# A change to a kernel

A Trainium2 kernel in Tile. Each change is traced through the code before it is run; then its result is given, and at the end why.

## The inputs

From the reference program:

~~~python
kernel_name = 'mk_macaron_d2_jaxref_r4_8c5c6d'
~~~

The reference program's inputs, by name, type and shape:

~~~text
L0_attn_x: float32 [8, 512, 256]
L0_attn_wq: float32 [256, 256]
L0_attn_wk: float32 [256, 256]
L0_attn_wv: float32 [256, 256]
L0_attn_in_proj_w: float32 [768, 256]
L0_attn_in_proj_b: float32 [768]
L0_attn_out_w: float32 [256, 256]
L0_attn_out_b: float32 [256]
L0_ffn_Wg: float32 [256, 8]
L0_ffn_W1: float32 [8, 256, 1024]
L0_ffn_b1: float32 [8, 1024]
L0_ffn_W2: float32 [8, 1024, 256]
L0_ffn_b2: float32 [8, 256]
L1_attn_w_q: float32 [16, 256, 64]
L1_attn_w_k: float32 [16, 256, 64]
L1_attn_w_v: float32 [16, 256, 64]
L1_attn_w_o: float32 [1024, 256]
L1_ffn_gate_w: float32 [16, 256]
L1_ffn_w1: float32 [16, 256, 128]
L1_ffn_w2: float32 [16, 128, 256]
L1_ffn_w3: float32 [16, 256, 128]
L1_ffn_ws1: float32 [256, 256]
L1_ffn_ws2: float32 [256, 256]
L1_ffn_ws3: float32 [256, 256]
~~~

## The kernel

This version passes the check below. Parts that the changes do not touch are left out, as marked.

~~~python
from contextlib import ExitStack
import numpy as np
import concourse.bass as bass
import concourse.tile as tile
from concourse import mybir
from concourse.masks import make_identity
F32 = mybir.dt.float32
BF16 = mybir.dt.bfloat16
I32 = mybir.dt.int32
AF = mybir.ActivationFunctionType
ALU = mybir.AluOpType
AX = mybir.AxisListType
# ... lines 13 to 19 left out
TT = NT // P
DC = D // P
QT = S // P
# ... lines 23 to 25 left out
ST = K0 // P
# ... lines 27 to 39 left out
class Kernel:
# ... lines 41 to 46 left out
        self.late = self.wide = None
# ... lines 48 to 73 left out
        self.same = const.tile([P, P], F32, name="same")
# ... lines 75 to 84 left out
        self.before = const.tile([P, P], F32, name="before")
# ... lines 86 to 90 left out
    def clear(self, zero, part, parts):
        a, b = SLOTS * part // parts, SLOTS * (part + 1) // parts
        for rows in (self.slots_d, self.ys_d):
            rows = rows.rearrange("(j p) d -> p j d", p=P)
            self.nc.sync.dma_start(out=rows[:, a:b, :], in_=bc(zero, 1, b - a))
# ... lines 96 to 124 left out
    def ln_apply(self, stats, g, xn, xnT, psum, tag, bufs):
        nc = self.nc
        mv, rstd = stats
        for i in range(QT):
            t = g * QT + i
            nc.vector.tensor_scalar(
                xn[:, i, :], self.x[:, t, :], mv[:, t, 0:1], rstd[:, t : t + 1],
                ALU.subtract, ALU.mult,
            )
        for c in range(DC):
            tp = psum.tile([P, CH], F32, name="tp", tag=tag, bufs=bufs)
            for i in range(QT):
                nc.tensor.transpose(tp[:, i * P : i * P + P], xn[:, i, c * P : c * P + P], self.ident)
            self.evict(xnT[:, c, :], tp, c)
    def evict(self, out, in_, n):
        if n % 2:
            self.nc.scalar.copy(out, in_)
        else:
            self.nc.vector.tensor_copy(out, in_)
    def ffn0(self, n, beside):
        with ExitStack() as ctx:
            E = mybir.EngineType
            with self.tc.manual_schedule(engines={E.PE, E.DVE, E.Activation, E.Pool}):
                self._ffn0(ctx, n, beside)
    def _ffn0(self, ctx, n, beside):
        nc, tc, w = self.nc, self.tc, self.w
        pool = ctx.enter_context(tc.tile_pool(name=f"f0_{n}", bufs=1))
        work = ctx.enter_context(tc.tile_pool(name=f"f0w_{n}", bufs=2))
        psum = ctx.enter_context(tc.tile_pool(name=f"f0p_{n}", bufs=2, space=PSUM))
# ... lines 154 to 159 left out
        J = TT // 2
# ... lines 161 to 170 left out
        lg = psum.tile([P, TT, E0], F32, name="lg", tag="rt", bufs=1)
        stats = mv, rstd = self.ln_tiles(pool)
        xns, xnTs = {}, {}
        def rows(g):
            xn = xns[g] = work.tile([P, QT, D], F32, name="xn", bufs=3)
            for i in range(QT):
                t = g * QT + i
                (nc.vector, nc.gpsimd)[i % 2].tensor_scalar(
                    xn[:, i, :], self.x[:, t, :], mv[:, t, 0:1], rstd[:, t : t + 1], ALU.subtract, ALU.mult
                )
            nc.sync.dma_start(out=xn_rows[:, g * QT : g * QT + QT, 0:D], in_=xn)
        def columns(g):
            xnT = xnTs[g] = work.tile([P, DC, CH], F32, name="xnT", bufs=2)
            for c in range(DC):
                tp = psum.tile([P, CH], F32, name="tp", tag="tp")
                for i in range(QT):
                    nc.tensor.transpose(tp[:, i * P : i * P + P], xns[g][:, i, c * P : c * P + P], self.ident)
                nc.scalar.copy(xnT[:, c, :], tp)
        def logits(g):
            for i in range(QT):
                for c in range(DC):
                    nc.tensor.matmul(
                        lg[:, g * QT + i, :], lhsT=xnTs[g][:, c, i * P : i * P + P], rhs=wg[:, c, :],
                        start=(c == 0), stop=(c == DC - 1),
                    )
# ... lines 196 to 205 left out
        for g in range(TT // QT):
            if g % 2 == 0 and g < 6:
                self.ln_range(pool, stats, (g // 2 + 1) * 8, 8)
            rows(g)
            columns(g)
            if g > 0:
                logits(g - 1)
        wts = weights(0)
        sigmoid(0, 24)
        logits(TT // QT - 1)
# ... lines 216 to 240 left out
            at = work.tile([P, 1], F32, name="at", bufs=4)
# ... lines 242 to 253 left out
                at = work.tile([P, 1], F32, name="at", bufs=4)
# ... lines 255 to 259 left out
        at = search(high, lower_bits)
# ... lines 261 to 263 left out
        at = search(vals, lambda: None)
# ... lines 265 to 273 left out
        more = psum.tile([P, 2], F32, name="more", tag="psI", bufs=1)
        total(more[:, 0:1], self.same, sums[:, 0:1])
        total(more[:, 1:2], self.before, sums[:, 1:2])
# ... lines 277 to 279 left out
        nc.vector.tensor_copy(lim, more[:, 1:2])
        nc.vector.tensor_scalar(lim, more[:, 0:1], lim[:, 0:1], -1.0, ALU.add, ALU.mult)
# ... lines 282 to 305 left out
        def indices(e):
# ... lines 307 to 311 left out
            two = work.tile([P, 2, J, 2 * ST], BF16, name="two")
            nc.vector.tensor_tensor(two[:, :, :, 0:ST], hot, bc(self.bands, 3, ST), ALU.mult)
            nc.vector.tensor_scalar(two[:, :, :, ST:], hot, self.lanes[:, 0:1], None, ALU.mult)
            ps = psum.tile([P, 2 * ST], F32, name="psI", tag="psI", bufs=1)
            for k in range(4):
# ... lines 317 to 321 left out
                for i in range(8):
                    nc.tensor.matmul(
                        ps, lhsT=hot_lo[:, i, :], rhs=two[:, c, j0 + i, :],
# ... lines 325 to 388 left out
        for e in range(E0):
# ... lines 390 to 393 left out
            if e == E0 // 2:
                beside()
# ... lines 396 to 405 left out
    def reload(self, groups):
        rows = self.acc_d.rearrange("(t p) d -> p t d", p=P)
        for g in groups:
            ts = slice(g * QT, g * QT + QT)
            self.nc.sync.dma_start(out=self.x[:, ts, :], in_=rows[:, ts, :])
    def attn0_weights(self, pool):
        nc, w = self.nc, self.w
        def load(name, cols):
            t = pool.tile([P, DC, cols], F32, name=f"{name}_sb")
            nc.sync.dma_start(out=t, in_=w[name].rearrange("(c p) o -> p c o", p=P))
            return t
        first = [load(x, D) for x in ("wqT", "wkT", "wvT")]
# ... lines 418 to 421 left out
        second = [load(x, D) for x in ("wqiT", "wkiT")]
# ... lines 423 to 428 left out
    def _attn0(self, ctx, weights):
        nc, tc, w = self.nc, self.tc, self.w
        pool = ctx.enter_context(tc.tile_pool(name="a0", bufs=1))
        work = ctx.enter_context(tc.tile_pool(name="a0w", bufs=2))
        psum = ctx.enter_context(tc.tile_pool(name="a0p", bufs=1, space=PSUM))
# ... lines 434 to 485 left out
        def based(b):
            rows = self.x[:, b * QT : b * QT + QT, :]
            nc.gpsimd.tensor_tensor(rows, rows, bc(bo, 1, QT), ALU.add)
        def normal(b):
            def run():
                mv, rstd = stats
                st = seq[b] = {}
                xn = st["xn"] = work.tile([P, QT, D], F32, name="xn", bufs=1)
                st["xnT"] = work.tile([P, DC, CH], F32, name="xnT")
                for i in range(QT):
                    t = b * QT + i
                    nc.vector.tensor_scalar(
                        xn[:, i, :], self.x[:, t, :], mv[:, t, 0:1], rstd[:, t : t + 1],
                        ALU.subtract, ALU.mult,
                    )
                if b > 1:
                    based(b)
            return run
        def turned(b, c):
            def run():
                st = seq[b]
                tp = bank("tp")
                for i in range(QT):
                    nc.tensor.transpose(
                        tp[:, i * P : i * P + P], st["xn"][:, i, c * P : c * P + P], self.ident
                    )
                nc.scalar.copy(st["xnT"][:, c, :], tp)
            return run
        def rope(b, n, c):
            def run():
# ... lines 516 to 523 left out
                nc.scalar.copy(raw, pp)
                engine = nc.vector if b == 0 and n == 0 else nc.gpsimd
                if engine is nc.vector:
# ... lines 527 to 539 left out
            return run
        def value(b, i):
            def run():
                st = seq[b]
                if i == 0:
                    st["v"] = work.tile([P, QT, H0, 32], F32, name="v")
                    nc.gpsimd.memset(st["v"][:, :, :, HD0:], 1.0)
                pp = bank("pv")[:, :D]
                for k in range(DC):
                    nc.tensor.matmul(
                        pp, lhsT=st["rope", 2][:, k, i * P : i * P + P], rhs=wvi[:, k, :],
                        start=(k == 0), stop=(k == DC - 1),
                    )
                nc.scalar.copy(st["v"][:, i, :, :HD0], pp.rearrange("p (h d) -> p h d", h=H0))
            return run
        def sides(b, m, a):
            def run():
                st = seq[b]
                pq = bank("pq")
                for k in range(DC):
                    nc.tensor.matmul(
                        pq, lhsT=second[a][:, k, m * P : m * P + P], rhs=st["rope", a][:, k, :],
                        start=(k == 0), stop=(k == DC - 1),
                    )
                t = work.tile([P, CH], F32, name=f"qk{a}", bufs=1)
                nc.scalar.activation(
                    t, pq, AF.Identity, bias=bqk[:, a, m : m + 1], scale=(1.0 / HD0**0.5, 1.0)[a]
                )
                for u in range(2):
                    n = NC * b + 2 * m + u
                    ch = chunk.setdefault(n, {})
                    to = ch[a] = wide[n % 6][a]
                    for h in range(4):
                        nc.sync.dma_start(
                            out=to[32 * h : 32 * h + HD0, :],
                            in_=t[(4 * u + h) * HD0 : (4 * u + h + 1) * HD0, :],
                        )
            return run
        def side(b, i):
            def run():
                o = seq[b]["o"]
                tp = psum.tile([P, DC, P], F32, name="tpo", tag="m", bufs=1)
                for c in range(DC):
                    nc.tensor.transpose(tp[:, c, :], o[:, i, c * P : c * P + P], self.ident)
                oT = seq[b]["oT", i] = work.tile([P, DC, P], F32, name="oT")
                nc.scalar.copy(oT, tp)
            return run
        def out(b, i):
            def run():
                t = b * QT + i
                yp = psum.tile([P, D], F32, name="yp", tag="m", bufs=1)
                for c in range(DC):
                    nc.tensor.matmul(
                        yp, lhsT=seq[b]["oT", i][:, c, :], rhs=wo[:, c, :], start=(c == 0), stop=(c == DC - 1)
                    )
                nc.vector.tensor_tensor(self.x[:, t, :], self.x[:, t, :], yp, ALU.add)
            return run
# ... lines 597 to 616 left out
        def lower(n):
            if n >= N:
                return None
            def run():
                tp = psum.tile([P, CH], F32, name="tpm", tag="m", bufs=1)
                for qt in range(QT):
                    nc.tensor.transpose(
                        tp[:, qt * P : qt * P + P], tops[n % 3][:, qt].rearrange("p h d -> p (h d)"), self.ident
                    )
                q = chunk[n][2] = work.tile([P, CH], F32, name="qm")
                nc.vector.tensor_tensor(q, chunk[n][0], tp, ALU.subtract)
            return run
# ... lines 629 to 644 left out
        def products(n, kt):
# ... lines 646 to 655 left out
            if kt == QT - 1:
                zs = ch["zs"] = work.tile([P, CH], F32, name="zs")
                nc.scalar.copy(zs, ch["z"])
        def divide(n):
            if n < 0:
                return None
            def run():
                b, c = divmod(n, NC)
                if c == 0:
                    seq[b]["o"] = work.tile([P, QT, D], F32, name="o")
                tp = psum.tile([P, CH], F32, name="tpz", tag="m", bufs=1)
                for qt in range(QT):
                    nc.tensor.transpose(
                        tp[:, qt * P : qt * P + P], chunk[n]["zs"][:, qt * P : qt * P + P], self.ident
                    )
                tz = work.tile([P, QT, 4, 32], F32, name="tz", bufs=1)
                nc.scalar.copy(tz.rearrange("p q h d -> p (q h d)"), tp)
                rec = work.tile([P, QT, 4], F32, name="rec", bufs=3)
                nc.vector.reciprocal(rec, tz[:, :, :, HD0])
                nc.gpsimd.tensor_tensor(
                    seq[b]["o"][:, :, 4 * c * HD0 : 4 * (c + 1) * HD0].rearrange("p q (h d) -> p q h d", h=4),
                    tz[:, :, :, :HD0], bc(rec, 3, HD0), ALU.mult,
                )
            return run
# ... lines 680 to 707 left out
        def do(*units):
            for unit in units:
                if unit is not None:
                    unit()
        E = mybir.EngineType
        with tc.manual_schedule(engines={E.PE, E.DVE, E.Activation}):
# ... lines 714 to 734 left out
            for g in range(G):
                n, kt = divmod(g, QT)
                b, half = divmod(g // 8, 2)
                if g % 8 == 0:
                    units = (first_half, second_half)[half](b)
# ... lines 740 to 747 left out
                one, two = units[g % 8]
# ... lines 749 to 751 left out
                do(one)
# ... lines 753 to 759 left out
                do(two)
# ... lines 761 to 764 left out
    def attn1_weights(self, got):
        w = self.w
        if got is None:
# ... lines 768 to 773 left out
    def attn1(self, weights, beside, after):
        with ExitStack() as ctx:
            self._attn1(ctx, weights, beside, after)
    def _attn1(self, ctx, weights, beside, after):
        nc, tc, w = self.nc, self.tc, self.w
        pool = ctx.enter_context(tc.tile_pool(name="a1", bufs=1, reuse_waits="tile"))
        work = ctx.enter_context(tc.tile_pool(name="a1w", bufs=2, reuse_waits="tile"))
        psum = ctx.enter_context(tc.tile_pool(name="a1p", bufs=1, space=PSUM, reuse_waits="tile"))
# ... lines 782 to 787 left out
        def prepare(b):
            st = seq[b] = {"z": []}
            def norm(c):
                def run():
                    mv, rstd = stats
                    if c == 0:
                        if b in (0, 3, 5):
                            self.ln_range(pool, stats, b * QT, {0: 3, 3: 2, 5: 3}[b] * QT)
                        st["xn"] = work.tile([P, QT, D], F32, name="xn", bufs=1)
                        st["xnT"] = work.tile([P, DC, CH], F32, name="xnT")
                        for i in range(QT):
                            t = b * QT + i
                            nc.vector.tensor_scalar(
                                st["xn"][:, i, :], self.x[:, t, :], mv[:, t, 0:1], rstd[:, t : t + 1],
                                ALU.subtract, ALU.mult,
                            )
                        rows = self.x[:, b * QT : b * QT + QT, :]
                        nc.gpsimd.tensor_tensor(rows, rows, st["xn"], ALU.add)
                    tp = psum.tile([P, CH], F32, name="tpn", tag="m", bufs=3)
                    for i in range(QT):
                        nc.tensor.transpose(
                            tp[:, i * P : i * P + P], st["xn"][:, i, c * P : c * P + P], self.ident
                        )
                    self.evict(st["xnT"][:, c, :], tp, c)
                return run
            def value(i, h):
                def run():
                    if i == 0:
                        st["v", h] = work.tile([P, QT, CH], F32, name="v", bufs=3)
                    pp = psum.tile([P, CH], F32, name="pv", tag="m", bufs=3)
                    for k in range(DC):
                        nc.tensor.matmul(
                            pp, lhsT=st["xnT"][:, k, i * P : i * P + P], rhs=wv[:, k, h * CH : h * CH + CH],
                            start=(k == 0), stop=(k == DC - 1),
                        )
                    nc.vector.tensor_copy(st["v", h][:, i, :], pp)
                return run
# ... lines 825 to 827 left out
        def heads(n):
            b, c = divmod(n, NC)
            ch = chunk[n] = {}
            def side(a):
                def run():
                    pp = psum.tile([P, CH], F32, name="pq", tag="m", bufs=3)
                    for k in range(DC):
                        nc.tensor.matmul(
                            pp, lhsT=(wq, wk)[a][:, k, c * P : c * P + P], rhs=seq[b]["xnT"][:, k, :],
                            start=(k == 0), stop=(k == DC - 1),
                        )
                    t = ch[a] = work.tile([P, CH], F32, name=f"qk{a}", bufs=3)
                    if a == 0:
                        nc.scalar.mul(t, pp, 1.0 / DK1**0.5)
                    else:
                        nc.vector.tensor_copy(t, pp)
                return run
# ... lines 845 to 879 left out
        def products(n):
            b, c = divmod(n, NC)
            ch = chunk[n]
            def run():
                zp = psum.tile([P, CH], F32, name="zp", tag="z", bufs=1)
                for k in range(QT):
                    for j in range(2):
                        h, at = divmod((2 * c + j) * DK1, CH)
                        nc.tensor.matmul(
                            zp[DK1 * j : DK1 * j + DK1, :], lhsT=seq[b]["v", h][:, k, at : at + DK1],
                            rhs=ch["eT"][:, j, k, :], start=(k == 0), stop=(k == QT - 1),
                        )
                rec = work.tile([P, QT, 2], F32, name="rec", bufs=3)
                nc.vector.reciprocal(rec, ch["sums"])
                wide = work.tile([P, QT, 2, DK1], F32, name="wide", bufs=1)
                nc.gpsimd.tensor_copy(wide, bc(rec, 3, DK1))
                ch["wide"], ch["zp"] = wide, zp
            def scale():
# ... lines 898 to 903 left out
                nc.scalar.copy(rs, rp)
# ... lines 905 to 907 left out
            return [run, scale]
        def project(b):
            def out(i):
                def run():
                    t = b * QT + i
                    yp = psum.tile([P, D], F32, name="yp", tag="m", bufs=3)
                    for c in range(NC):
                        nc.tensor.matmul(
                            yp, lhsT=seq[b]["z"][c][:, i * P : i * P + P], rhs=wo[:, c, :],
                            start=(c == 0), stop=(c == NC - 1),
                        )
                    nc.vector.tensor_tensor(self.x[:, t, :], self.x[:, t, :], yp, ALU.add)
                return run
# ... lines 921 to 926 left out
        steps = after.routing(0, front.lg, front.pool, row_psum, lambda: None)
        groups = after.parts[0] // QT
        def ahead(n):
            i = n - (NC * groups + 2)
            if i == 0:
                front.stats()
            elif 1 <= i <= groups:
                return front.units(i - 1, row_psum)
            elif groups < i:
                advance(steps, 6)
            return []
        with tc.manual_schedule(engines={mybir.EngineType.PE, mybir.EngineType.Pool}):
            for piece in prepare(0) + heads(0) + heads(1):
# ... lines 940 to 942 left out
            coming = prepare(1)
            for n in range(N):
                b, c = divmod(n, NC)
                if c == 0:
                    coming = prepare(b + 1) if b + 1 < B else []
# ... lines 948 to 953 left out
                for half in range(2):
# ... lines 955 to 959 left out
                    if half == 0 and n > 0:
                        for _ in range(min(TOPK, len(beside))):
                            beside.pop(0)(behind)
                    t = 2 * n + half - 2 * N + after.parts[0]
# ... lines 964 to 980 left out
    def topk(self, pool, vals, n, k, hots):
# ... lines 982 to 985 left out
        for r in range(k):
            m = pool.tile([P, T], F32, name="m", bufs=2)
            nc.vector.tensor_reduce(m, left, AX.X, ALU.max)
            yield
# ... lines 990 to 992 left out
            yield
# ... lines 994 to 996 left out
            yield
            if r < k - 1:
                nc.vector.scalar_tensor_tensor(left, hots[:, r], -2.0, left, ALU.mult, ALU.add)
class Grouped:
    def __init__(self, k, n, parts):
        self.k, self.n, self.parts = k, n, parts
        last = len(parts) - 1
        self.base = [sum(parts[:h]) for h in range(last + 2)]
# ... lines 1005 to 1008 left out
        self.closed = [0] + [sum(h <= g for h, _ in order) for g in range(last)]
# ... lines 1010 to 1015 left out
        self.groups = []
        for at, (h, j) in enumerate(order):
            g = self.groups[-1] if self.groups else None
            if g and g[0] == h and g[1] + g[2] == j and g[2] < 4 and at not in self.ready:
                g[2] += 1
            else:
                self.groups.append([h, j, 1])
        late = k.late
        self.slot = late.tile([P, TOPK, TT], I32, name="slot", bufs=2)
# ... lines 1025 to 1027 left out
        self.rest = late.tile([P, E1], F32, name="rest")
        self.ends = late.tile([P, 2], F32, name="ends")
        self.ended = late.tile([P, 2, len(parts)], F32, name=f"ended{len(parts)}")
        self.stats = k.ln_tiles(late)
        self.sent, self.of_part = [], [[] for _ in parts]
        self.got, self.y = [], {}
        self.stored = []
    def rows(self, engine, out, t):
        mv, rstd = self.stats
        engine.tensor_scalar(
            out, self.k.x[:, t, :], mv[:, t, 0:1], rstd[:, t : t + 1], ALU.subtract, ALU.mult
        )
    def send(self, h, t, row):
        nc, tc = self.k.nc, self.k.tc
        at = self.base[h] + t
        for r in range(TOPK):
# ... lines 1044 to 1048 left out
            before = self.sent[-4:-3]
# ... lines 1050 to 1052 left out
            tc.declare_no_dep(inst, group=f"read{self.n}", reason="rows of other tiles")
            tc.add_to_no_dep_group(f"slots{self.n}", inst)
            self.sent.append(inst)
            self.of_part[h].append(inst)
    def routing(self, h, lg, pool, row_psum, then):
        k, nc = self.k, self.k.nc
        HT = self.parts[h]
# ... lines 1060 to 1068 left out
        yield
# ... lines 1070 to 1074 left out
        yield from k.topk(pool, best, N_GROUPS, TOPK_GROUPS, gh)
        nc.vector.tensor_tensor(gh[:, 0], gh[:, 0], gh[:, 1], ALU.add)
        masked = pool.tile([P, HT, E1], F32, name="masked")
        nc.vector.tensor_tensor(
            masked.rearrange("p t (g j) -> p (t g) j", g=N_GROUPS), grouped,
            bc(gh[:, 0].rearrange("p t g -> p (t g)"), 2, GS), ALU.mult,
        )
        yield
        hots = pool.tile([P, TOPK, HT, E1], F32, name="hots")
        yield from k.topk(pool, masked, E1, TOPK, hots)
        chosen = pool.tile([P, E1, HT], F32, name="chosen")
        view = chosen.rearrange("p e t -> p t e")
        nc.vector.tensor_tensor(view, hots[:, 0], hots[:, 1], ALU.add)
        nc.vector.tensor_tensor(view, view, hots[:, 2], ALU.add)
        yield
        nc.vector.tensor_tensor(view, view, hots[:, 3], ALU.add)
        flat = "p e t -> p (e t)"
        carry = pool.tile([P, E1, HT], F32, name="masked")
        nc.vector.memset(carry, 1.0)
        nc.vector.memset(carry[:, :, 0:1], 0.0)
        yield
        yield
        pb = row_psum(E1 * HT)
        nc.tensor.matmul(pb, lhsT=k.ones, rhs=chosen.rearrange(flat), start=True, stop=True)
        at = pool.tile([P, E1, HT], F32, name=f"left{E1}")
        nc.vector.tensor_tensor_scan(at.rearrange(flat), carry.rearrange(flat), pb, 0.0, ALU.mult, ALU.add)
        count = pool.tile([P, E1], I32, name="count")
        nc.vector.tensor_copy(count, at[:, :, HT - 1])
        nc.vector.tensor_tensor(at.rearrange(flat), at.rearrange(flat), pb, ALU.subtract)
        pa = row_psum(E1 * HT)
        nc.tensor.matmul(pa, lhsT=k.tri, rhs=chosen.rearrange(flat), start=True, stop=True)
        def small(name, dtype=F32, cols=E1):
            return pool.tile([P, cols], dtype, name=name)
        over_i, over, tiles = small("over_i", I32), small("over"), small("tiles")
        nc.vector.tensor_scalar(over_i, count, P - 1, None, ALU.bitwise_and)
# ... lines 1110 to 1115 stand in the diff
        nc.vector.tensor_tensor_scan(full, k.ones[:, 0:E1], tiles, first, ALU.mult, ALU.add)
        begin, limit, jump = small("begin"), small("limit"), small("jump")
        nc.vector.tensor_tensor(begin, full, tiles, ALU.subtract)
        nc.vector.tensor_scalar(begin, begin, float(P), None, ALU.mult)
        nc.vector.tensor_scalar(limit, tiles, float(P), None, ALU.mult)
        if h == 0:
            nc.vector.scalar_tensor_tensor(jump, k.iota[:, 0:E1], -1.0, full, ALU.mult, ALU.subtract)
            nc.vector.tensor_scalar(jump, jump, float(SLOTS - 1), float(P), ALU.add, ALU.mult)
# ... lines 1124 to 1130 stand in the diff
            limit, jump, more, other = small("limit2"), small("jump2"), small("more"), small("other")
            nc.vector.tensor_tensor(limit, jumps[0][0], self.free, ALU.add)
            nc.vector.tensor_tensor(more, over, self.free, ALU.is_ge)
            nc.vector.tensor_tensor_scan(other, k.ones[:, 0:E1], more, self.ends[:, 1:2], ALU.mult, ALU.add)
            nc.vector.scalar_tensor_tensor(jump, other, -1.0, self.rest, ALU.mult, ALU.subtract)
            nc.vector.tensor_scalar(jump, jump, float(SLOTS - 1), float(P), ALU.add, ALU.mult)
            jumps.append((limit, jump))
            yield
        beyond = [pool.tile([P, E1, HT], F32, name=x) for x in ("masked", "score2")[: len(jumps)]]
        for b, (limit, jump) in zip(beyond, jumps):
            nc.vector.tensor_tensor(b, at, bc(limit, 2, HT), ALU.is_ge)
            nc.vector.tensor_tensor(b, b, bc(jump, 2, HT), ALU.mult)
        yield
        nc.vector.tensor_tensor(at, at, bc(begin, 2, HT), ALU.add)
        for b in beyond:
            nc.vector.tensor_tensor(at, at, b, ALU.add)
        yield
        ts = slice(self.base[h], self.base[h + 1])
        where = pool.tile([P, TOPK, HT], F32, name="where")
        for r in range(0, TOPK, 2):
            pick = pool.tile([P, 2, HT, E1], F32, name="pick")
            nc.vector.tensor_tensor(
                pick, hots[:, r : r + 2], bc(at.rearrange("p e t -> p t e"), 1, 2), ALU.mult
            )
            nc.vector.tensor_reduce(where[:, r : r + 2], pick, AX.X, ALU.add)
        nc.vector.tensor_copy(self.slot[:, :, ts], where)
        then()
        yield
        past = small("past")
        nc.vector.tensor_scalar(
            past, full, k.lanes[:, 0:1], None, ALU.is_le, ALU.add, accum_out=self.ended[:, 0, h : h + 1]
        )
        last = h == len(self.parts) - 1
# ... lines 1164 to 1169 left out
        elif last or len(self.parts) > 1:
# ... lines 1171 to 1174 left out
        yield
        yield
        yield
        row = row_psum(P)
        nc.tensor.matmul(row[0:1, :], lhsT=number, rhs=k.ident, start=True, stop=True)
        tiles = slice(self.closed[h], P if last else self.closed[h + 1])
# ... lines 1181 to 1183 left out
        yield
        if not last:
# ... lines 1186 to 1190 left out
            else:
                nc.vector.tensor_copy(self.ends[:, 1:2], other[:, E1 - 1 :])
                nc.vector.tensor_scalar(jump, jump, 1.0 / P, 1.0, ALU.mult, ALU.add)
                nc.vector.tensor_tensor(jump, jump, more, ALU.mult)
                nc.vector.tensor_tensor(self.rest, self.rest, jump, ALU.add)
                nc.vector.scalar_tensor_tensor(self.free, more, float(P), self.free, ALU.mult, ALU.add)
                nc.vector.tensor_tensor(self.free, self.free, over, ALU.subtract)
            yield
        nc.vector.tensor_tensor(hots, hots, bc(score, 1, TOPK), ALU.mult)
        yield
# ... lines 1201 to 1203 left out
    def gather(self, t, r):
# ... lines 1205 to 1216 left out
        for store, tiles in self.stored:
# ... lines 1218 to 1220 left out
        tc.declare_no_dep(inst, group=f"stored{self.n}", keep=keep, reason="rows of other tiles")
        tc.add_to_no_dep_group(f"got{self.n}", inst)
        self.got.append(inst)
    def add(self, t, r, behind=None):
# ... lines 1225 to 1228 left out
        if behind is not None:
            self.k.tc.add_manual_dep(inst, behind.name, ORDER, reason="its rows may be late")
    def collect(self, then=None):
        def step(t, r):
            def run(behind=None):
                if t >= 2:
                    self.add(t - 2, r, behind)
                    if then is not None and r == TOPK - 1:
                        then(t - 2)
                if t < TT:
                    self.gather(t, r)
            return run
        return [step(t, r) for t in range(TT + 2) for r in range(TOPK)]
    def enter(self, ctx):
# ... lines 1243 to 1245 left out
        self.work = ctx.enter_context(tc.tile_pool(name=f"f1w_{n}", bufs=2, reuse_waits="tile"))
        self.route = ctx.enter_context(tc.tile_pool(name=f"f1r_{n}", bufs=1, reuse_waits="tile"))
        self.psum = ctx.enter_context(tc.tile_pool(name=f"f1p_{n}", bufs=1, space=PSUM, reuse_waits="tile"))
        self.xn = k.wide.tile([P, TT, D], F32, name="wide")
        self.xnT, self.acts, self.lg = {}, {}, {}
# ... lines 1251 to 1271 left out
                out=self.w13[:, es, :, INTER:], in_=w["w3"][es].rearrange("e (c p) i -> p e c i", p=P)
            )
            nc.sync.dma_start(out=self.w2[:, es], in_=w["w2"][es].rearrange("e p d -> p e d"))
    def normal(self, g):
        for t in range(g * QT, g * QT + QT):
            self.rows(self.k.nc.vector, self.xn[:, t, :], t)
    def columns(self, g):
        nc = self.k.nc
        self.xnT[g] = self.pool.tile([P, DC, CH], F32, name="xnT", bufs=5)
        for c in range(DC):
            tp = self.psum.tile([P, CH], F32, name="tp", tag="x", bufs=2)
            for i in range(QT):
                nc.tensor.transpose(
                    tp[:, i * P : i * P + P], self.xn[:, g * QT + i, c * P : c * P + P], self.k.ident
                )
            nc.scalar.copy(self.xnT[g][:, c, :], tp)
    def logits(self, g):
        lg = self.row_psum(QT * E1).rearrange("p (t e) -> p t e", e=E1)
        for i in range(QT):
            for c in range(DC):
                self.k.nc.tensor.matmul(
                    lg[:, i, :], lhsT=self.xnT[g][:, c, i * P : i * P + P], rhs=self.gw[:, c, :],
                    start=(c == 0), stop=(c == DC - 1),
                )
        h = sum(g * QT >= b for b in self.base[1:-1])
        if h not in self.lg:
            self.lg[h] = self.route.tile([P, self.parts[h], E1], F32, name="lg", bufs=2)
        at = g * QT - self.base[h]
        self.k.nc.vector.tensor_copy(self.lg[h][:, at : at + QT, :], lg)
    def prepare(self, h):
        k = self.k
        a, b = self.base[h], self.base[h + 1]
        for t in range(a, b, 2):
            k.ln_moments(self.route, self.stats, t, 2)
# ... lines 1306 to 1320 stand in the diff
                self.send(h, t, self.xn[:, self.base[h] + t, :])
        return self.routing(h, self.lg[h], self.route, self.row_psum, send)
    def row_psum(self, cols):
        t = self.psum.tile([P, CH], F32, name="pp", tag="lg", bufs=1)
        return t[:, :cols]
    def shared(self, g):
        nc, x = self.k.nc, self.k.x
        SC = SHARED // P
        def hidden(s):
            hs = []
            def pe():
                for wt in (self.ws1, self.ws3):
                    hp = self.psum.tile([P, CH], F32, name="hp", tag="h", bufs=2)
                    for c in range(DC):
                        nc.tensor.matmul(
                            hp, lhsT=wt[:, c, s * P : s * P + P], rhs=self.xnT[g][:, c, :],
                            start=(c == 0), stop=(c == DC - 1),
                        )
                    hs.append(hp)
                sg = self.work.tile([P, CH], F32, name="sg")
                nc.scalar.activation(sg, hs[0], AF.Silu)
                hs.append(sg)
            def dve():
                at = self.acts[g, s] = self.work.tile([P, CH], F32, name="at", bufs=4)
                nc.vector.tensor_tensor(at, hs[2], hs[1], ALU.mult)
            return pe, dve
        def outputs(i):
            box = []
            t = g * QT + i
            def pe():
                yp = self.psum.tile([P, D], F32, name="yp", tag="y", bufs=2)
                box.append(yp)
                for c in range(SC):
                    nc.tensor.matmul(
                        yp, lhsT=self.acts[g, c][:, i * P : i * P + P], rhs=self.ws2[:, c, :],
# ... lines 1356 to 1361 left out
    def tile_steps(self):
        k, nc, tc = self.k, self.k.nc, self.k.tc
        psum, work = self.psum, self.work
        LOAD = 4
        where = [(g, i, a + i) for g, (h, a, n) in enumerate(self.groups) for i in range(n)]
        st = [{} for _ in where]
        xs, ys = {}, {}
        def load(g):
            if g >= len(self.groups) or g in xs:
                return
            h, a, n = self.groups[g]
            assert all(len(self.of_part[i]) == TOPK * self.parts[i] for i in range(h + 1))
            xs[g] = work.tile([P, LOAD, D], F32, name="xs", bufs=3)
            inst = nc.sync.dma_start(
                out=xs[g][:, :n, :], in_=k.slots_d.rearrange("(j p) d -> p j d", p=P)[:, a : a + n, :]
            ).ins
            sent = [i for part in self.of_part[: h + 1] for i in part]
            for other in sent:
                tc.add_manual_dep(inst, other.name, SYNC, reason="all rows of the part are there")
            if h < len(self.parts) - 1:
                tc.declare_no_dep(inst, group=f"slots{self.n}", keep=sent, reason="rows of other tiles")
                tc.add_to_no_dep_group(f"read{self.n}", inst)
        def turn(j):
            g, i, number = where[j]
            h = self.groups[g][0]
# ... lines 1387 to 1390 left out
            nc.scalar.copy(st[j]["xT"], tp)
            if number < FULL:
                e = nc.tensor.value_load(self.owner[0:1, number : number + 1], min_val=0, max_val=E1 - 1)
            else:
                e = SLOTS - 1 - number
            st[j]["e"] = bass.ds(e, 1) if number < FULL else slice(e, e + 1)
            if i == 0:
                load(g + 1)
                if g + 2 < len(self.groups) and self.groups[g + 2][0] == h:
                    load(g + 2)
        def hide(j):
            hp = psum.tile([P, 2, P], F32, name="hs", tag="h", bufs=2)
            for c in range(DC):
                nc.tensor.matmul(
                    hp.rearrange("p a i -> p (a i)"), lhsT=st[j]["xT"][:, c, :],
                    rhs=self.w13[:, st[j]["e"], c, :].rearrange("p e i -> p (e i)"),
                    start=(c == 0), stop=(c == DC - 1),
                )
            sg = work.tile([P, P], F32, name="sgs", bufs=3)
            nc.scalar.activation(sg, hp[:, 0, :], AF.Silu)
            st[j]["a"] = work.tile([P, P], F32, name="as", bufs=4)
            nc.vector.tensor_tensor(st[j]["a"], sg, hp[:, 1, :], ALU.mult)
        def back(j):
            tp = psum.tile([P, P], F32, name="tpa", tag="a", bufs=1)
            nc.tensor.transpose(tp, st[j]["a"], k.ident)
            st[j]["aT"] = work.tile([P, P], F32, name="aT", bufs=3)
            nc.scalar.copy(st[j]["aT"], tp)
        def give(j):
            g, i, number = where[j]
            h, a, n = self.groups[g]
            yp = psum.tile([P, D], F32, name="yps", tag="y", bufs=2)
            nc.tensor.matmul(
                yp, lhsT=st[j]["aT"],
                rhs=self.w2[:, st[j]["e"], :].rearrange("p e d -> p (e d)"), start=True, stop=True,
# ... lines 1425 to 1431 stand in the diff
                ).ins
                tc.declare_no_dep(inst, group=f"got{self.n}", reason="rows of other tiles")
                tc.add_to_no_dep_group(f"stored{self.n}", inst)
                self.stored.append((inst, n))
        def step(i):
            for stage, lag in ((turn, 0), (hide, 1), (back, 3), (give, 4)):
                if 0 <= i - lag < len(where):
                    stage(i - lag)
        return load, step, len(where) + 4
def advance(steps, n):
    for _ in range(n):
        if next(steps, "end") == "end":
            return False
    return True
class Pump:
    def __init__(self):
# ... lines 1448 to 1453 stand in the diff
                pe, dve = self.units.pop(0)
# ... lines 1455 to 1462 stand in the diff
    nc = k.nc
    with ExitStack() as ctx, k.tc.manual_schedule(engines={E.PE, E.DVE, E.Activation, E.Pool, E.SP}):
        k.reload(range(2))
        f.enter(ctx)
        f.shared_weights()
        k.reload(range(2, TT // QT))
        f.expert_weights()
        pump = Pump()
# ... lines 1471 to 1516 stand in the diff
            step(i)
            if i >= begin and i % 8 == 0 and (weights is None or len(weights) < 4):
                weights = k.attn1_weights(weights)
            if i >= begin and len(coming) > (TT + 2 - f.base[2]) * TOPK:
                coming.pop(0)()
        return weights, coming
class Front:
    def __init__(self, k, f, ctx):
        self.k, self.f = k, f
        self.pool = ctx.enter_context(k.tc.tile_pool(name="front", bufs=1, reuse_waits="tile"))
        self.gw = self.pool.tile([P, DC, E1], F32, name="gw")
        k.nc.sync.dma_start(out=self.gw, in_=k.w["gate_wT"].rearrange("(c p) e -> p c e", p=P))
        self.lg = self.pool.tile([P, f.parts[0], E1], F32, name="chosen")
        self.xn = {}
    def stats(self):
        self.k.ln_range(self.pool, self.f.stats, 0, self.f.parts[0])
    def normal(self, t, n):
        if t % QT == 0:
            self.xn = self.pool.tile([P, QT, D], F32, name="xn")
        for i in range(t % QT, t % QT + n):
            self.f.rows(self.k.nc.gpsimd, self.xn[:, i, :], t - t % QT + i)
        return self.xn
    def units(self, g, row_psum):
        k, nc = self.k, self.k.nc
        xn = self.normal(g * QT, QT)
        xnT = self.pool.tile([P, DC, CH], F32, name="xnT")
        def column(c):
            def run():
                tp = row_psum(CH)
                for i in range(QT):
                    nc.tensor.transpose(tp[:, i * P : i * P + P], xn[:, i, c * P : c * P + P], k.ident)
                k.evict(xnT[:, c, :], tp, c)
            return run
        def logits():
            lg = row_psum(QT * E1).rearrange("p (t e) -> p t e", e=E1)
            for i in range(QT):
                for c in range(DC):
                    nc.tensor.matmul(
                        lg[:, i, :], lhsT=xnT[:, c, i * P : i * P + P], rhs=self.gw[:, c, :],
                        start=(c == 0), stop=(c == DC - 1),
                    )
            nc.vector.tensor_copy(self.lg[:, g * QT : g * QT + QT, :], lg)
        return [column(c) for c in range(DC)] + [logits]
    def send(self, t):
        self.f.send(0, t, self.normal(t, 1)[:, t % QT, :])
def ffn1_after(k, f, out):
# ... lines 1563 to 1565 left out
    with ExitStack() as ctx, k.tc.manual_schedule(engines={E.PE, E.DVE, E.Activation, E.Pool, E.SP}):
        f.enter(ctx)
        a = f.parts[0]
        load, step, total = f.tile_steps()
        f.expert_weights()
        load(0)
        f.shared_weights()
        part = f.prepare(1)
        while advance(part, 1):
            pass
        part = f.route_and_send(1)
# ... lines 1577 to 1583 left out
        rest, more = list(range(a // QT)), True
        for i in range(total):
            step(i)
            more = more and advance(part, 2)
            if not more and rest and i % 4 == 0:
# ... lines 1589 to 1592 left out
        pump = Pump()
        order = list(range(a // QT, TT // QT)) + list(range(a // QT))
        def hidden(g):
            def turned():
                if g not in f.xnT:
                    f.columns(g)
# ... lines 1599 to 1603 left out
        groups = [hidden(g) for g in order]
        pump.feed(groups[0][0])
        for one, two in zip(groups, groups[1:]):
            pump.feed(two[0] + one[1])
        pump.feed(groups[-1][1])
        at = 0
        while pump.units or pump.pending:
            pump.run(1)
# ... lines 1612 to 1614 left out
        for late in coming:
            late()
def tile_kernel(tc, w, out):
    with ExitStack() as ctx:
# ... lines 1619 to 1626 left out
        k.late = ctx.enter_context(tc.tile_pool(name="late", bufs=1))
        k.wide = ctx.enter_context(tc.tile_pool(name="wide", bufs=1))
        one = Grouped(k, 0, (8, 8, 8, 8))
        weights, coming = ffn1_before(k, one)
        two = Grouped(k, 1, (20, 12))
        k.attn1(weights, coming, two)
        ffn1_after(k, two, out)
# ... lines 1634 to 1692 left out
~~~

## The check

Each version is built for the chip and then run in the instruction-level simulator with its race detector on. The run must end, and the outputs must be finite and agree with the reference within bounds. A version can fail by a data race, a semaphore race, a deadlock, NaN or inf, wrong values, a read of memory that it has not written, or a refusal by the build. The simulator fills memory that was never written with NaN and refuses most reads of bytes that still belong to an earlier tile. Tile gives a tile its slot at its first write; tiles of one tag take their slots in the order in which the code first writes them, while other ready work may be reordered; a deadlock over slots is found when the kernel is built.

## Change 1, to the kernel above

~~~diff
--- before.py
+++ after.py
@@ -1110,6 +1110,7 @@
         nc.vector.tensor_scalar(count, count, 7, None, ALU.arith_shift_right)
         nc.vector.tensor_copy(tiles, count)
         nc.vector.tensor_copy(over, over_i)
+        nc.vector.tensor_tensor(at.rearrange(flat), at.rearrange(flat), pa, ALU.add)
         yield
         full = small("full")
         first = 0.0 if h == 0 else self.ends[:, 0:1]
@@ -1124,7 +1125,6 @@
         else:
             nc.vector.scalar_tensor_tensor(jump, self.rest, 1.0, full, ALU.add, ALU.subtract)
             nc.vector.scalar_tensor_tensor(jump, jump, float(P), self.free, ALU.mult, ALU.subtract)
-        nc.vector.tensor_tensor(at.rearrange(flat), at.rearrange(flat), pa, ALU.add)
         yield
         jumps = [(limit, jump)]
         if h > 0:
@@ -1306,15 +1306,14 @@
             yield
         k.ln_finish(self.route, self.stats, a, b - a)
         yield
-        for g in range(a // QT, b // QT):
-            for t in range(g * QT, g * QT + QT, 2):
-                for i in range(t, t + 2):
-                    self.rows(k.nc.vector, self.xn[:, i, :], i)
+        for t in range(a, b, 2):
+            for i in range(t, t + 2):
+                self.rows(k.nc.vector, self.xn[:, i, :], i)
+            yield
+        for work in (self.columns, self.logits):
+            for g in range(a // QT, b // QT):
+                work(g)
                 yield
-            self.columns(g)
-            yield
-            self.logits(g)
-            yield
     def route_and_send(self, h):
         def send():
             for t in range(self.parts[h]):
@@ -1425,7 +1424,10 @@
             )
             if i == 0:
                 ys["at"] = work.tile([P, LOAD, D], F32, name="ys", bufs=2)
-            nc.vector.tensor_copy(ys["at"][:, i, :], yp)
+            if j < self.closed[-1] and len(self.parts) > 2:
+                nc.scalar.copy(ys["at"][:, i, :], yp)
+            else:
+                nc.vector.tensor_copy(ys["at"][:, i, :], yp)
             if i == n - 1:
                 inst = nc.sync.dma_start(
                     out=k.ys_d.rearrange("(j p) d -> p j d", p=P)[:, a : a + n, :], in_=ys["at"][:, :n, :]
@@ -1448,6 +1450,10 @@
         self.units, self.pending = [], None
     def feed(self, more):
         self.units += more
+    def flush(self):
+        if self.pending is not None:
+            self.pending()
+            self.pending = None
     def run(self, n):
         for _ in range(n):
             if self.units:
@@ -1455,8 +1461,7 @@
                 pe()
             else:
                 dve = None
-            if self.pending is not None:
-                self.pending()
+            self.flush()
             self.pending = dve
 def ffn1_before(k, f):
     E = mybir.EngineType
@@ -1471,46 +1476,39 @@
         groups = [f.shared(g) for g in range(TT // QT)]
         load, step, total = f.tile_steps()
         at = 0
-        def units(*which):
-            for g in which:
-                pump.feed(groups[g][0])
-                if g > 0:
-                    pump.feed(groups[g - 1][1])
-        def beside(routing, preparing):
-            more = advance(routing, 2)
-            return advance(preparing, 1) or more
         one = f.prepare(0)
         while advance(one, 1):
             pass
-        routing, preparing = f.route_and_send(0), f.prepare(1)
-        units(0, 1)
-        while beside(routing, preparing):
+        for h in range(2):
+            pair = groups[2 * h : 2 * h + 2]
+            pump.feed(pair[0][0] + pair[1][0] + pair[0][1] + pair[1][1])
+            routing, preparing, more = f.route_and_send(h), f.prepare(h + 1), True
+            while more:
+                sent = bool(f.of_part[h])
+                more = advance(routing, 3)
+                if sent:
+                    more = advance(preparing, 2) or more
+                pump.run(1)
+        pump.flush()
+        load(0)
+        for h in (2, 3):
+            one, two = groups[2 * h], groups[2 * h + 1]
+            pump.feed(one[0] + two[0] + one[1] + two[1])
+            routing, preparing, more = f.route_and_send(h), f.prepare(3) if h == 2 else iter(()), True
+            while at < f.closed[h - 1] or more:
+                if at < f.closed[h - 1]:
+                    step(at)
+                    at += 1
+                if at % 4 == 0 or at == f.closed[h - 1]:
+                    pump.run(1)
+                more = advance(routing, 2)
+                more = advance(preparing, 1) or more
+                pump.flush()
+        while pump.units or pump.pending:
             pump.run(1)
-        load(0)
-        routing, preparing = f.route_and_send(1), f.prepare(2)
-        units(2, 3)
-        while beside(routing, preparing):
-            pump.run(1)
-        routing, preparing = f.route_and_send(2), f.prepare(3)
-        for h in (2, 3):
-            more = True
-            while at < f.closed[h - 1]:
-                step(at)
-                at += 1
-                more = beside(routing, preparing)
-            units(h + 2)
-            while more:
-                more = beside(routing, preparing)
-                pump.run(1)
-            if h == 2:
-                routing, preparing = f.route_and_send(3), iter(())
         while at < f.closed[3]:
             step(at)
             at += 1
-        units(6, 7)
-        pump.feed(groups[7][1])
-        while pump.units or pump.pending:
-            pump.run(1)
         coming = f.collect()
         begin, weights = f.ready[0] + 6, None
         for i in range(at, total):
~~~

### Trace

**1. The diff in order.**
- `routing`: `at += pa` moves ahead of one `yield`. It touches `at` and PSUM tag `lg` (bufs=1).
- `prepare`: rows for the whole part, then all `columns`, then all `logits`. It touches `xn`, `xnT` (bufs=5), tags `x` and `lg`, and tile `lg` (bufs=2).
- `give`: for `j < self.closed[-1]` with more than two parts, `ys` is written by ScalarE. It touches tag `y` (bufs=2) and `ys` (bufs=2).
- `Pump`: a `flush` method is split out of `run`.
- `ffn1_before`: a new interleaving of routing, preparing, shared units and tile steps. It touches tags `h`, `y`, `x`, `lg`, and `at` (bufs=4).

**2. The moved add.** `pb` and `pa` share the single `lg` slot. The order is: matmul to `pb`, scan reads `pb`, `at - pb`, matmul to `pa`, then `at + pa`. Does anything between the old and new places read or write `at`? The lines between form `full`, `begin`, `limit` and `jump`, none of which use `at`. The first consumer is `tensor_tensor(b, at, bc(limit, 2, HT), ALU.is_ge)`, after both places. The slot now frees before the yield, so a `logits` traced at that yield no longer meets an open `pa`.

**3. `prepare` order.** Parts are (8, 8, 8, 8) and each group has four tiles, so part h has groups 2h and 2h+1. `rows` for all eight tiles precede `columns`, which read `self.xn[:, g * QT + i, ...]`. `logits(g)` reads `self.xnT[g]`, set in `columns(g)`. Each `logits` allocates `lg` and copies it out by VectorE before yielding, so no PSUM row stays open. For (20, 12), `prepare(1)` covers groups 5, 6 and 7: three `xnT` tiles within five.

**4. `xnT` slots.** Allocation order is groups 0 to 7 with five slots. Group 5 needs group 0 released, group 6 needs 1, group 7 needs 2. Are the hidden units that read 0, 1 and 2 traced before those copies?
- Groups 0 and 1 are made before the first loop, and 2 and 3 during h=0.
- `columns(5)` comes in the h=1 loop. The h=0 feed starts with `pair[0][0] + pair[1][0]`, and that loop pumps one unit per trip.
- Before `then()` the printed routing has about 27 yields (assuming two group rounds and four expert rounds). At three a trip that is nine or ten trips, then about seven more for `prepare(1)`.
- `at` has four slots, and the earlier order already held two groups of hidden tiles together, so each group has at most two hidden units. The h=0 feed is at most 4 + 8 = 12 units, which fit the roughly seventeen trips.
- Hidden units of group 2 open the h=1 feed, ahead of `columns(7)` in h=2.

Each reader therefore precedes the reuse.

**5. The `at` slots.** Order per pair is hidden one, hidden two, outputs one, outputs two. At two per group, four tiles are live. The next pair's first hidden result needs `acts[0, 0]` released by the outputs of group 0, which were fed earlier. The deferral also matters: with hid0a, hid0b, hid1a, hid1b, out0, the first output's `pe` is traced before hid1b's `dve`, but it reads only group 0, whose last `dve` was traced inside hid1a's run. Outputs of group 1 come later still.

**6. Pending units against tile steps.** Question: can `hide` wait on a pending unit that stands behind it on VectorE? A hidden unit fills both `h` slots, and its multiply, in `dve`, frees one. Its Silu, in `pe`, frees the other, so even if `step` came before that multiply, `hide`'s matmul could take that slot and would not wait for the multiply.
- After h=1, `pump.flush()` runs before `load(0)`.
- In h=2 and h=3 a trip is `step(at)`, `pump.run(1)`, `advance(routing, 2)`, `advance(preparing, 1)`, `pump.flush()`.

Between run and flush only routing and preparing are traced; their printed PSUM tags are `lg` and `x`, not `h` or `y`. The next `step` finds nothing pending. The final `while pump.units or pump.pending` drains before the remaining steps. This closes for `y` as well, which `give` shares with outputs.

**7. Pending in h=0 and h=1.** The multiply of unit n is traced right after unit n+1's `pe`. VectorE work queued before it depends only on PE work traced before n+1, so n+1's wait for the slot resolves.

**8. Loop ends and names.** In h=0, `sent` is false until `then()` fills `of_part[0]`. Several routing yields follow `then()`, so preparing starts before routing ends, and `more = advance(preparing, 2) or more` keeps the loop until both finish. So `lg[1]` exists when `route_and_send(1)` evaluates `self.lg[h]`; likewise `lg[2]` after h=1 and `lg[3]` after h=2. `lg[2]` reuses the slot of `lg[0]`, whose routing is over. In h=3 `iter(())` ends at once.

**9. Loads and their assertion.** `load(0)` runs after parts 0 and 1 are sent. The h=2 loop stops at `closed[1]`; its last group's turn calls `load(g + 1)` for part 1, already sent. The h=3 loop stops at `closed[2]`, and its next load is part 2, sent in h=2. Steps up to `closed[3]` touch part 3, sent in h=3. The assertion holds each time. `xs` has three slots: loading g+2 needs g−1, whose turns are traced. The manual dependencies on `sent` are unchanged.

**10. `give` on ScalarE.** `nc.scalar.copy(ys["at"][:, i, :], yp)` reads PSUM and writes fp32 SBUF; the Trainium skill's PSUM page lists ScalarE as a PSUM reader, so the operand is legal. The matmul precedes it in the trace and its `aT` copy came one step earlier on ScalarE, so no cycle forms. The store reads `ys` after all n copies as an ordinary tracked dependency; its `declare_no_dep` names only group `got`. `closed[-1]` is `closed[3]`, and the third-part ranges are complete there.

**11. `x`.** Outputs of groups 2h and 2h+1 add into `x` only after `prepare(h)` has taken moments and rows. Nothing later in `prepare` reads those tiles.

**12. What stays hidden.** The scratch tags of `ln_moments` and `ln_finish`, lines 1181 to 1183, and lines 1387 to 1390 are left out. Nothing printed shows them conflicting with the new interleaving.

**13. Weighing.** The riskiest new access is `hide` taking an `h` slot just after a pumped unit; `pump.flush()` ends each trip with nothing pending. The slot counts for `xnT` and `at` also close, and no fault was found. A pass is expected, with a slot deadlock in left-out routing lines as the main residual risk.

Verdict before the run: it passes the check (chance of passing: 84 in 100).

### Result

The version passed the check. It also gave the right result on a Trainium2 chip.

## Why change 1 passed

A near version deadlocked:

~~~text
DeadlockException: Deadlock detected!
Tile rest_18561 (needed by I-26079, InstTensorScalarPtr from kernel.py::1189) is waiting for a slot of tag 'rest' (without tag= or offset=, a tile's tag is its name) of pool 'late' (bufs=1); all of that tag's slots are held by rest_12538.
Tile ends_18562 (needed by I-26080, InstMemset from kernel.py::1190) is waiting for a slot of tag 'ends' (without tag= or offset=, a tile's tag is its name) of pool 'late' (bufs=1); all of that tag's slots are held by ends_12539.
Tile pp_13985 (needed by I-13986, InstMatmult from kernel.py::1292) is waiting for a slot of tag 'lg' of pool 'f1p_0' (bufs=1); all of that tag's slots are held by pp_13976.
[cut]
~~~

From that version to this one:

~~~diff
--- before.py
+++ after.py
@@ -1111,4 +1111,5 @@
         nc.vector.tensor_copy(tiles, count)
         nc.vector.tensor_copy(over, over_i)
+        nc.vector.tensor_tensor(at.rearrange(flat), at.rearrange(flat), pa, ALU.add)
         yield
         full = small("full")
@@ -1125,5 +1126,4 @@
             nc.vector.scalar_tensor_tensor(jump, self.rest, 1.0, full, ALU.add, ALU.subtract)
             nc.vector.scalar_tensor_tensor(jump, jump, float(P), self.free, ALU.mult, ALU.subtract)
-        nc.vector.tensor_tensor(at.rearrange(flat), at.rearrange(flat), pa, ALU.add)
         yield
         jumps = [(limit, jump)]
~~~

The risk is the single slot of tag `lg` (bufs=1), shared by `pb`, `pa` and every `logits` row. This version reads `pa` for the last time in `nc.vector.tensor_tensor(at.rearrange(flat), at.rearrange(flat), pa, ALU.add)` before the yield, so the slot can free before preparing is traced.

The near version left that add after the yield. In the h=2 loop `advance(routing, 2)` alternates with `advance(preparing, 1)`. By the printed lines that yield is routing's 24th, the end of trip 12. Preparing's twelfth advance follows 4+1+4+2 yields and is the first `logits`. Its matmul needs the slot `pa` holds; its VectorE copy was traced ahead of the add that frees it. VectorE keeps traced order under `manual_schedule`, so neither moves. The message names the waiter, `pp_13985` at a matmul, and the holder `pp_13976`; that the holder is `pa` is a likely reading. The waits for `rest` and `ends` are likely consequences.

In the original kernel trip 12 called `columns` (tag `x`), and the add opened trip 13 before its `logits`; alignment protected it. The rule comes from the code and the message.

The trace in hindsight. Step 2 decided it: after the move "a `logits` traced at that yield no longer meets an open `pa`". It did not count the trips, 24 routing yields against 11 preparing yields, that make this meeting real. Step 6 is false in "a trip is `step(at)`, `pump.run(1)`": the step needs `at < f.closed[h - 1]`, and the run needs `at % 4 == 0 or at == f.closed[h - 1]`; the flush still ends each trip. Step 13 put the risk at the `h` slot, while the near version failed on `lg`. The pass settles the doubt over a slot deadlock in left-out routing lines. The two hidden units per group in steps 4 and 5 are an upper bound that step 4 drew from the earlier order and the four `at` slots; `SHARED` itself is not printed.

To carry over. When two generators are re-interleaved under a manual schedule and share a one-slot PSUM tag, count yields on both sides and check that no tile of that tag stays unread across a yield where the other takes the slot.
